# A change to a kernel

A Trainium2 kernel in Tile for eight cores. Each change is traced through the code before it is run; then its result is given, and at the end why.

## The inputs

From the reference program:

~~~python
kernel_name = 'mk_seq_preln_d1_jaxref_r8_70b0e6'
~~~

The reference program's inputs, by name, type and shape, before any split over the cores:

~~~text
L0_attn_x: bfloat16 [1, 1024, 256]
L0_attn_Wq: bfloat16 [256, 256]
L0_attn_bq: bfloat16 [256]
L0_attn_Wk: bfloat16 [256, 256]
L0_attn_bk: bfloat16 [256]
L0_attn_Wv: bfloat16 [256, 256]
L0_attn_bv: bfloat16 [256]
L0_attn_Wo: bfloat16 [256, 256]
L0_attn_bo: bfloat16 [256]
L0_ffn_gate_w: bfloat16 [256, 768]
L0_ffn_up_w: bfloat16 [256, 768]
L0_ffn_down_w: bfloat16 [768, 256]
L0_ffn_gate_scale: bfloat16 [768]
L0_ffn_up_scale: bfloat16 [768]
L0_ffn_down_scale: bfloat16 [256]
~~~

## The kernel

This version passes the check below.

~~~python
import numpy as np
import ml_dtypes
from contextlib import ExitStack
import concourse.bass as bass
from concourse import mybir
from concourse.libnrt import CoreAddress, get_dma_mask_from_physical, logical_to_physical_core_id
BF = mybir.dt.bfloat16
F32 = mybir.dt.float32
I16 = mybir.dt.int16
ALU = mybir.AluOpType
ACTF = mybir.ActivationFunctionType
NORM2_MAX = 240.0 ** 2
G8 = [list(range(8))]
ALL8 = ("core_a", "core_b", "hbm")
NH, E, FI = 16, 256, 768
def input_shard_spec():
    return {"L0_attn_x": (None, ALL8, None)}
def _const_tables():
    hm = np.zeros((128, 8, 128), np.float32)
    for p in range(128):
        hm[p, p // 16] = 1.0
    d = np.arange(128) % 16
    theta = np.power(10000.0, -(d // 2 * 2).astype(np.float64) / 16.0).astype(np.float32)
    sign = np.where(d % 2 == 0, -1.0, 1.0)
    slot = np.arange(128)
    per = []
    for r in range(8):
        mask = (slot[:, None] <= 8 * np.arange(16)[None, :] + r).astype(np.float64)
        ang = ((128 * r + slot)[None, :].astype(np.float32) * theta[:, None]).astype(np.float64)
        per.append(np.concatenate([np.cos(ang), np.sin(ang) * sign[:, None], mask], axis=1))
    b = lambda a: a.astype(ml_dtypes.bfloat16)
    cen = (np.eye(256) - 1.0 / 256).reshape(2, 128, 256).transpose(1, 0, 2).reshape(128, 512)
    shm = np.where(np.arange(1031)[None, :] - 7 <= 8 * slot[:, None], 0.0, -1e30)
    return b(shm), b(np.concatenate([hm.reshape(128, 1024), cen], axis=1)), b(np.concatenate(per, axis=0))
def kernel(tc, ins, outs):
    nc = tc.nc
    out = outs[0]
    shm_np, hm_np, tab_np = _const_tables()
    shm_d = nc.inline_tensor(shm_np, name="shifted_mask")
    hm_d = nc.inline_tensor(hm_np, name="head_tab")
    tab_d = nc.inline_tensor(tab_np, name="core_tab")
    V, S, P, G, SP = nc.vector, nc.scalar, nc.tensor, nc.gpsimd, nc.sync
    with ExitStack() as st:
        sb = st.enter_context(tc.sbuf_pool(name="sb", bufs=1))
        ps = st.enter_context(tc.psum_pool(name="ps", bufs=1))
        T = lambda shape, dt, name: sb.tile(shape, dt, name=name)
        B = lambda bank, shape, dt, name, off=0: ps.tile(shape, dt, name=name, offset=2048 * bank + off)
        st.enter_context(tc.manual_schedule())
        x_sb = T([128, E], BF, "x_sb"); xs = T([128, 2, E], BF, "xs"); xq_sb = T([128, 2, E], BF, "xq_sb"); bob = T([128, E], BF, "bob")
        tab = T([128, 272], BF, "tab"); ident = T([128, 128], BF, "ident"); hmc = T([128, 1536], BF, "hmc")
        hmx = hmc[:, 0:1024].rearrange("p (h q) -> p h q", h=8)
        cen = hmc[:, 1024:1536].rearrange("p (t e) -> p t e", t=2)
        wk = T([128, 2, E], BF, "wk"); wq = T([128, 2, E], BF, "wq")
        wv = T([128, 2, E], BF, "wv"); wo = T([128, 2, E], BF, "wo")
        brow = T([128, 3, E], BF, "brow"); brs = T([128, 2, E], BF, "brs"); scl = T([128, 384], BF, "scl"); uscol = T([128, 1], BF, "uscol"); usb = T([128, 1], F32, "usb")
        fw = T([128, 768], BF, "fw")
        wt = lambda n: ins[n][:, :].rearrange("(t p) e -> p t e", p=128)
        row = lambda n: ins[n][:].rearrange("(o f) -> o f", o=1)
        V.memset(brow[:], 0.0)
        SP.dma_start(out=x_sb[:], in_=ins["L0_attn_x"][0])
        SP.dma_start(out=bob[:], in_=row("L0_attn_bo").broadcast_to([128, E]))
        S.dma_start(out=wq[:], in_=wt("L0_attn_Wq"))
        S.dma_start(out=wk[:], in_=wt("L0_attn_Wk"))
        for i, b in enumerate(("bq", "bk", "bv")):
            G.dma_start(out=brow[0:1, i, :], in_=row("L0_attn_" + b))
        pid = SP.partition_id()
        S.dma_start(out=wv[:], in_=wt("L0_attn_Wv"))
        SP.dma_start(out=tab[:], in_=tab_d[bass.ds(pid * 128, 128), :])
        SP.dma_start(out=hmc[:], in_=hm_d[:, :])
        SP.dma_start(out=wo[:], in_=wt("L0_attn_Wo"))
        ti = SP.snap(pid * 3 // 4)
        SP.dma_start(out=fw[:, 0:256].rearrange("p (k c) -> p k c", k=2), in_=wt("L0_ffn_gate_w").rearrange("p k (t c) -> t p k c", t=6)[bass.ds(ti, 1)].rearrange("o p k c -> (o p) k c"))
        SP.dma_start(out=fw[:, 256:512].rearrange("p (k c) -> p k c", k=2), in_=wt("L0_ffn_up_w").rearrange("p k (t c) -> t p k c", t=6)[bass.ds(ti, 1)].rearrange("o p k c -> (o p) k c"))
        SP.dma_start(out=fw[:, 512:768], in_=ins["L0_ffn_down_w"][bass.ds(ti * 128, 128), :])
        SP.dma_start(out=scl[:, 0:128], in_=row("L0_ffn_gate_scale")[:, bass.ds(ti * 128, 128)].broadcast_to([128, 128]))
        SP.dma_start(out=uscol[:], in_=ins["L0_ffn_up_scale"][bass.ds(ti * 128, 128)].rearrange("(f o) -> f o", o=1))
        SP.dma_start(out=scl[:, 128:384], in_=row("L0_ffn_down_scale").broadcast_to([128, E]))
        mask = tab[:, 256:272]
        negm = T([128, 1024], BF, "negm")
        dz = T([128, 512], BF, "dz"); V.memset(dz[:], 0.0)
        mhalf = T([128, 1], F32, "mhalf"); V.memset(mhalf[:], -0.5)
        dum = T([128, 1], F32, "dum")
        S.activation(dum[:], mhalf[:], ACTF.Exp)
        onef = T([128, 128], BF, "onef"); V.memset(onef[:], 1.0)
        ones = onef[0:1, :]
        G.affine_select(out=ident[:], in_=onef[:], compare_op=ALU.is_equal, fill=0.0, base=0, pattern=[[-1, 128]], channel_multiplier=1)
        vp = T([128, NH, 17], BF, "vp")
        V.memset(vp[:, :, 16:17], 1.0)
        Pt = [T([128, 8, 128], BF, "P%d" % R) for R in range(8)]
        V.memset(Pt[4][:, :, 0:64], 0.0)
        V.memset(brs[:], 0.0)
        for R in (1, 2, 3):
            V.memset(Pt[R][:, :, 0:16 * R], 0.0)
        dmy = B(7, [128, 512], F32, "dmy")
        def spin(n, w=512, d=None):
            for _ in range(n):
                P.matmul((d or dmy)[:, 0:w], lhsT=dz[:, 0:128], rhs=dz[:, 0:w], start=True, stop=True)
        def ln_stats(src, nm):
            stt = T([128, 6], F32, nm + "s"); mv = T([128, 2], F32, nm + "mv")
            ve = T([128, 1], F32, nm + "ve"); rs = T([128, 1], F32, nm + "rs")
            V.bn_stats(stt[:], src)
            V.bn_aggr(mv[:], stt[:])
            V.tensor_scalar(ve[:], mv[:, 1:2], 1e-5, None, ALU.add)
            G.tensor_tensor(rs[:], ve[:], mhalf[:], ALU.pow)
            return mv, rs
        def ln_apply(dst, src, st_):
            V.tensor_scalar(dst, src, st_[0][:, 0:1], st_[1][:], ALU.subtract, ALU.mult)
        swp = lambda ap: ap.rearrange("p (i s) -> p i s", s=2)[:, :, ::-1]
        def w_transpose(p, w, t):
            for k in range(2):
                P.transpose(p[:, k, :], w[:, t, k * 128:(k + 1) * 128], ident[:])
        def bias_mm(p, bi, half):
            for s in range(2):
                P.matmul(p[:, s, :], lhsT=(brs if s else brow)[:, bi, half * 128:half * 128 + 128], rhs=onef[:], start=(s == 0), stop=False, skip_group_check=True)
        def proj(p, wT, half):
            for s in range(2):
                for k in range(2):
                    P.matmul(p[:, s, :], lhsT=wT[half][s][:, k, :], rhs=xnT[:, k, :], start=False, stop=(k == 1), skip_group_check=True)
        kg = [T([128, 8, 128], BF, "kg%d" % i) for i in range(2)]
        qg = [T([128, 128], BF, "qg%d" % i) for i in range(2)]
        vg = T([128, 8, NH * 17], BF, "vg")
        wgl = T([128, 8, 768], BF, "wgl")
        ng = T([128, 8, 32], BF, "ng")
        ccm = tc.collective(replica_groups=G8, shared_outs=[xq_sb[:], kg[0][0:64], kg[0][64:128], qg[0][:], qg[1][:], kg[1][:], vg[:], ng[:], wgl[:]], sems=8)
        cc = ccm.__enter__()
        sems = cc.sems
        arriving = {}
        def bcast(i, dst, src, **kw):
            inc, dsts = arriving.get(i, (0, []))
            arriving[i] = (inc + cc.remote_dma_broadcast_einops(dst, src, remote_sem=sems[i], **kw), dsts + [dst])
        def acquire(i):
            cc.wait_inc(sems[i], arriving[i][0], acquire=arriving[i][1])
        wTs = {n: [[T([128, 2, 128], BF, "%sT%d%d" % (n, t, s)) for s in range(2)] for t in range(2)] for n in ("wq", "wk")}
        def evac_half(n, t, p):
            S.copy(wTs[n][t][0][:], p[:])
            S.copy(wTs[n][t][1][:].rearrange("p k (i s) -> p k i s", s=2), p[:].rearrange("p k (i s) -> p k i s", s=2)[:, :, :, ::-1])
        spin(5)
        stk = ln_stats(x_sb[:], "lnk")
        xn = T([128, E], BF, "xn"); xnT = T([128, 2, 128], BF, "xnT")
        for R in (7, 6):
            G.memset(Pt[R][:, :, 0:16 * R], 0.0)
        ln_apply(xn[:], x_sb[:], stk)
        V.tensor_copy(brs[0:1].rearrange("p k (i s) -> p (k i) s", s=2), swp(brow[0:1, 0:2, :].rearrange("p k f -> p (k f)")))
        pwT = [B(i, [128, 2, 128], BF, "pw%d" % i) for i in range(4)]
        wl = (("wq", 0, wq), ("wk", 0, wk), ("wq", 1, wq), ("wk", 1, wk))
        def w_prep(i):
            n, t, w = wl[i]
            w_transpose(pwT[i], w, t)
            evac_half(n, t, pwT[i])
        w_prep(0)
        spin(1, 256)
        w_prep(1)
        w_prep(2)
        pq = [B(4, [128, 2, 128], F32, "pq0"), B(0, [128, 2, 128], F32, "pq1")]
        pk = [B(5, [128, 2, 128], F32, "pk0"), B(1, [128, 2, 128], F32, "pk1")]
        xp = B(6, [128, 2, 128], BF, "xp")
        for k in range(2):
            P.transpose(xp[:, k, :], xn[:, k * 128:(k + 1) * 128], ident[:])
        sxb = T([128, 1], F32, "sxb"); mxb = T([128, 1], F32, "mxb")
        V.scalar_tensor_tensor(xs[:, 0, :], x_sb[:], 1.0, bob[:], ALU.mult, ALU.add, accum_out=sxb[:])
        V.tensor_copy(xnT[:], xp[:])
        V.tensor_scalar(mxb[:], sxb[:], 1.0 / E, None, ALU.mult)
        V.tensor_scalar(xs[:, 1, :], xs[:, 0, :], mxb[:], None, ALU.subtract)
        bcast(0, xq_sb[:].rearrange("p t e -> p (t e)"), xs[:].rearrange("p t e -> p (t e)"), rearrange="R (c S) f -> S (R c) f", sizes={"c": 16, "S": 8})
        fe = T([128, 768], BF, "fe"); fq = T([128, 768], BF, "fq")
        w_prep(3)
        bias_mm(pq[0], 0, 0)
        bias_mm(pk[0], 1, 0)
        kT = [T([128, 128], BF, "kT%d" % i) for i in range(2)]
        qs = [T([128, 8, 16], BF, "qs%d" % i) for i in range(2)]
        t_ = {}
        def rmul(p, nm):
            t_[nm] = T([128, 2, 128], BF, "r" + nm)
            V.tensor_tensor(t_[nm][:], p[:], tab[:, 0:256].rearrange("p (s q) -> p s q", s=2), ALU.mult)
        def radd(dst, nm):
            r = (lambda ap: ap.rearrange("p (c s) -> p c s", s=8)) if nm[0] == "q" else (lambda ap: ap)
            V.tensor_tensor(dst, r(t_[nm][:, 0, :]), r(t_[nm][:, 1, :]), ALU.add)
        A2A = dict(rearrange="R p (S c) -> S p (R c)", sizes={"S": 8, "c": 16})
        qbd = [[T([128, 4, 128], BF, "qbd%d%d" % (i, g)) for g in range(2)] for i in range(2)]
        def expand(half):
            for hg in range(2):
                V.tensor_tensor(qbd[half][hg][:], qg[half][:].unsqueeze(1).broadcast_to([128, 4, 128]), hmx[:, 4 * hg:4 * hg + 4, :], ALU.mult)
        proj(pq[0], wTs["wq"], 0)
        rmul(pq[0], "q0")
        proj(pk[0], wTs["wk"], 0)
        rmul(pk[0], "k0")
        radd(qs[0][:].rearrange("p s c -> p c s"), "q0")
        radd(kT[0][:], "k0")
        bcast(1, qg[0][:], qs[0][:].rearrange("p s c -> p (s c)"), **A2A)
        for i, rows in enumerate((slice(0, 64), slice(64, 128))):
            bcast(2 + i, kg[0][rows], kT[0][rows, :], repeat="R p f -> S p R f")
        wvT = T([128, 2, E], BF, "wvT"); woT = T([128, 2, E], BF, "woT"); woc = T([128, 2, E], BF, "woc")
        pwv = B(6, [128, 2, 2, 128], BF, "pwv")
        for t in range(2):
            w_transpose(pwv[:, t], wv, t)
        S.copy(wvT[:].rearrange("p k (t f) -> p t k f", t=2), pwv[:])
        bias_mm(pq[1], 0, 1)
        bias_mm(pk[1], 1, 1)
        proj(pq[1], wTs["wq"], 1)
        rmul(pq[1], "q1")
        proj(pk[1], wTs["wk"], 1)
        rmul(pk[1], "k1")
        acquire(1)
        expand(0)
        pwo = B(2, [128, 2, 2, 128], BF, "pwo"); pwc = B(6, [128, 2, E], F32, "pwc")
        for t in range(2):
            w_transpose(pwo[:, t], wo, t)
        S.copy(woT[:].rearrange("p k (t f) -> p t k f", t=2), pwo[:])
        pv = B(7, [128, E], F32, "pv")
        P.matmul(pv[:], lhsT=onef[:], rhs=brow[:, 2, :], start=True, stop=False)
        for k in range(2):
            P.matmul(pv[:], lhsT=xnT[:, k, :], rhs=wvT[:, k, :], start=False, stop=(k == 1))
        for k in range(2):
            for t in range(2):
                P.matmul(pwc[:, k, :], lhsT=wo[:, t, k * 128:(k + 1) * 128], rhs=cen[:, t, :], start=(t == 0), stop=(t == 1))
        S.copy(vp[:, :, 0:16], pv[:].rearrange("p (h d) -> p h d", d=16))
        S.copy(woc[:], pwc[:])
        bcast(0, vg[:], vp[:].rearrange("p h d -> p (h d)"), repeat="R p f -> S p R f")
        radd(qs[1][:].rearrange("p s c -> p c s"), "q1")
        radd(kT[1][:], "k1")
        bcast(7, qg[1][:], qs[1][:].rearrange("p s c -> p (s c)"), **A2A)
        bcast(4, kg[1][:], kT[1][:], repeat="R p f -> S p R f")
        G.memset(Pt[5][:, :, 0:80], 0.0)
        nrm = T([128, 32], BF, "nrm"); sq = [T([128, 128], BF, "sq%d" % i) for i in range(4)]
        for i, v in enumerate((kT[0][:], kT[1][:], qs[0][:].rearrange("p s c -> p (s c)"), qs[1][:].rearrange("p s c -> p (s c)"))):
            G.tensor_tensor(sq[i][:], v, v, ALU.mult)
        V.tensor_scalar(fe[:].bitcast(I16), fw[:].bitcast(I16), 0x7F80, None, ALU.bitwise_and)
        V.tensor_scalar(fe[:], fe[:], 2.0 ** -6, 24.0, ALU.max, ALU.mult)
        G.tensor_copy(usb[:], uscol[:])
        xbc = xq_sb[:, 1, :]
        def x_bo(p):
            P.matmul(p, lhsT=ident[:], rhs=xq_sb[:, 0, :], start=True, stop=True)
        po = [B(6, [128, 8, 17], F32, "po0"), None]
        def po_zero(half):
            P.matmul(po[half][:].rearrange("p h d -> p (h d)"), lhsT=dz[:, 0:128], rhs=dz[:, 0:136], start=True, stop=True)
        f2 = lambda t: t[:, 0:256].rearrange("p (k c) -> p k c", k=2)
        round_ops = [
            lambda: V.tensor_tensor(fw[:], fw[:], fe[:], ALU.add),
            lambda: (G.tensor_tensor(fw[:, 0:256], fw[:, 0:256], fe[:, 0:256], ALU.subtract),
                     G.tensor_tensor(fw[:, 512:768], fw[:, 512:768], fe[:, 512:768], ALU.subtract),
                     G.tensor_tensor(fq[:, 256:512], fw[:, 256:512], fe[:, 256:512], ALU.subtract)),
            lambda: V.tensor_tensor(f2(fq), f2(fw), scl[:, 0:128].unsqueeze(1).broadcast_to([128, 2, 128]), ALU.mult),
            lambda: V.scalar_tensor_tensor(fq[:, 512:768], fw[:, 512:768], usb[:], scl[:, 128:384], ALU.mult, ALU.mult),
        ]
        chunks = [(0, c) for c in ((4,), (0,), (1, 7), (2, 6), (3, 5))] + [(1, c) for c in ((0,), (1, 7), (2, 6), (3, 5), (4,))]
        SLB = (4, 2, 0)
        sviews = {}
        def smm(c):
            half, Rs = chunks[c]
            one = Rs == (4,)
            Sp = B(SLB[c % 3], [128, 2, 256 if one else 512], F32, "S%d" % c)
            off = 0
            views = []
            for R in Rs:
                w = 128 - 16 * R
                for hg in range(2):
                    P.matmul(Sp[:, hg, off:off + 4 * w].rearrange("p (h q) -> p h q", h=4), lhsT=kg[half][:, R, :],
                             rhs=qbd[half][hg][:, :, 16 * R:], start=c != 9 or hg == 0, stop=True, skip_group_check=c == 9)
                for hg in range(2 if c == 9 else 0):
                    P.matmul(Sp[:, hg, off:off + 4 * w].rearrange("p (h q) -> p h q", h=4)[:, :, 0:16], lhsT=ident[:], rhs=mneg[:], start=False, stop=True, skip_group_check=True)
                views.append((R, Sp[:, :, off:off + 4 * w].rearrange("p g (h q) -> p g h q", h=4)))
                off += 4 * w
            sviews[c] = views
        def smm_split(c, hg):
            R, rows = chunks[c][1][0], slice(0, 128 if hg else 64)
            w = 128 - 16 * R
            Sp = B(SLB[c] + hg, [128, 4, w], F32, "S%d%d" % (c, hg))
            P.matmul(Sp[:], lhsT=kg[0][rows, R, :], rhs=qbd[0][hg][rows, :, 16 * R:], start=True, stop=True)
            sviews[c, hg] = Sp
        def exps_split(c, hg):
            R = chunks[c][1][0]
            S.activation(Pt[R][:, 4 * hg:4 * hg + 4, 16 * R:], sviews[c, hg][:], ACTF.Exp, scale=0.25)
        def exps(c):
            for R, v in sviews[c]:
                S.activation(Pt[R][:, :, 16 * R:].rearrange("p (g h) q -> p g h q", g=2), v, ACTF.Exp, scale=0.25)
        def masks(c):
            for R in chunks[c][1]:
                dg = Pt[R][:, :, 16 * R:16 * R + 16]
                V.tensor_tensor(dg, dg, mask.unsqueeze(1).broadcast_to([128, 8, 16]), ALU.mult)
        def scores(c):
            smm(c); exps(c); masks(c)
        def pvs(c):
            half, Rs = chunks[c]
            for R in Rs:
                for h in range(8):
                    P.matmul(po[half][:, h, :], lhsT=Pt[R][:, h, :], rhs=vg[:, R, (half * 8 + h) * 17:(half * 8 + h + 1) * 17],
                             start=False, stop=True, skip_group_check=True)
        oT = T([128, 2, 128], BF, "oT")
        def safe_attention():
            sm = T([128, 1024], F32, "sm"); pb = T([128, 1024], BF, "pb"); pbT = T([128, 8, 128], BF, "pbT")
            rm = T([128, 1], F32, "rm"); nb = T([128, 1], F32, "nb")
            for half in range(2):
                pof = B(4, [128, 8, 17], F32, "pof%d" % half)
                P.matmul(pof[:].rearrange("p h d -> p (h d)"), lhsT=dz[:, 0:128], rhs=dz[:, 0:136], start=True, stop=True)
                for h in range(8):
                    Sf = B(0, [128, 1024], F32, "Sf%d%d" % (half, h))
                    for b in range(2):
                        P.matmul(Sf[:, 512 * b:512 * b + 512], lhsT=qbd[half][h // 4][:, h % 4, :],
                                 rhs=kg[half][:, 4 * b:4 * b + 4, :].rearrange("p r k -> p (r k)"), start=True, stop=True)
                    for b in range(2):
                        V.tensor_tensor(sm[:, 512 * b:512 * b + 512], Sf[:, 512 * b:512 * b + 512], negm[:, 512 * b:512 * b + 512], ALU.add)
                    V.tensor_reduce(rm[:], sm[:], mybir.AxisListType.X, ALU.max)
                    V.tensor_scalar(nb[:], rm[:], -0.25, None, ALU.mult)
                    S.activation(pb[:], sm[:], ACTF.Exp, bias=nb[:], scale=0.25)
                    ptf = B(2, [128, 8, 128], BF, "ptf%d%d" % (half, h))
                    for R in range(8):
                        P.transpose(ptf[:, R, :], pb[:, 128 * R:128 * R + 128], ident[:])
                    V.tensor_copy(pbT[:], ptf[:])
                    for R in range(8):
                        P.matmul(pof[:, h, :], lhsT=pbT[:, R, :], rhs=vg[:, R, (half * 8 + h) * 17:(half * 8 + h + 1) * 17],
                                 start=False, stop=True, skip_group_check=True)
                rd = T([128, 8], F32, "rdf%d" % half); on = T([128, 8, 16], BF, "onf%d" % half)
                V.reciprocal(rd[:], pof[:, :, 16])
                V.tensor_tensor(on[:], pof[:, :, 0:16], rd[:].unsqueeze(2).broadcast_to([128, 8, 16]), ALU.mult)
                opf = B(2, [128, 128], BF, "opf%d" % half)
                P.transpose(opf[:], on[:].rearrange("p h d -> p (h d)"), ident[:])
                V.tensor_copy(oT[:, half, :], opf[:])
            for i in (None, 0, 1):
                x1c(i)
                x1cc(i)
                x1(0, i)
                x1(1, i)
        def normalise(half):
            rd = T([128, 8], F32, "rd%d" % half); on = T([128, 8, 16], BF, "on%d" % half)
            V.reciprocal(rd[:], po[half][:, :, 16])
            V.tensor_tensor(on[:], po[half][:, :, 0:16], rd[:].unsqueeze(2).broadcast_to([128, 8, 16]), ALU.mult)
            return on
        def o_transpose(half, on):
            P.transpose(op[half], on[:].rearrange("p h d -> p (h d)"), ident[:])
            V.tensor_copy(oT[:, half, :], op[half])
        mneg = T([128, 4, 16], BF, "mneg")
        acquire(2)
        smm_split(0, 0)
        smm_split(1, 0)
        exps_split(0, 0)
        exps_split(1, 0)
        acquire(3)
        smm_split(0, 1)
        smm_split(1, 1)
        exps_split(0, 1)
        exps_split(1, 1)
        po_zero(0)
        smm(2)
        masks(0)
        round_ops[0]()
        masks(1)
        pn = B(7, [128, 32], F32, "pn")
        for i in range(4):
            P.matmul(pn[:, 8 * i:8 * i + 8], lhsT=sq[i][:], rhs=hmx[:, :, 0], start=True, stop=True)
        V.tensor_copy(nrm[:], pn[:])
        bcast(5, ng[:], nrm[:], repeat="R p f -> S p R f")
        acquire(7)
        expand(1)
        round_ops[1]()
        smm(3)
        exps(2)
        V.memset(negm[0:1, 0:1], 0.0)
        SP.dma_start(out=negm[:], in_=shm_d[:, bass.ds(7 - pid, 1024)])
        acquire(0)
        pvs(0)
        smm(4)
        exps(3)
        masks(2)
        pvs(1)
        acquire(4)
        smm(5)
        exps(4)
        pvs(2)
        smm(6)
        exps(5)
        masks(3)
        acquire(5)
        nm = T([128, 32], BF, "nm"); nmx = T([16, 2], F32, "nmx"); okf = T([16, 1], BF, "okf"); thr = T([16, 1], F32, "thr")
        flag = T([1, 1], mybir.dt.int32, "flag")
        V.memset(thr[:], NORM2_MAX)
        G.tensor_scalar(mneg[:], mask.unsqueeze(1).broadcast_to([128, 4, 16]), 1.0, 1e30, ALU.subtract, ALU.mult)
        V.tensor_reduce(nm[:], ng[:].rearrange("p r c -> p c r"), mybir.AxisListType.X, ALU.max)
        round_ops[2]()
        round_ops[3]()
        bcast(6, wgl[:], fq[:], repeat="R p f -> S p R f")
        exps(6)
        ptn = B(7, [16, 2, 128], BF, "ptn")
        for i in range(2):
            P.transpose(ptn[:, i, :], nm[:, 16 * i:16 * i + 16], ident[:])
        masks(4)
        V.tensor_reduce(nmx[:], ptn[:], mybir.AxisListType.X, ALU.max)
        V.scalar_tensor_tensor(okf[:], nmx[:, 0:1], nmx[:, 1:2], thr[:], ALU.mult, ALU.is_le)
        pvs(3)
        smm(7)
        exps(7)
        pvs(4)
        pfl = B(7, [1, 1], F32, "pfl")
        P.matmul(pfl[:], lhsT=okf[:], rhs=onef[0:16, 0:1], start=True, stop=True)
        V.tensor_copy(flag[:], pfl[:])
        on0 = normalise(0)
        masks(5)
        smm(8)
        exps(8)
        po[1] = B(7, [128, 8, 17], F32, "po1")
        po_zero(1)
        t6 = B(6, [128, 512], F32, "t6")
        op = [t6[:, 256:320].bitcast(BF), None]
        pvs(5)
        masks(6)
        o_transpose(0, on0)
        acquire(6)
        ccm.__exit__(None, None, None)
        yg = T([128, 8, E], BF, "yg")
        cc2 = st.enter_context(tc.collective(replica_groups=G8, shared_outs=[yg[:]], sems=3))
        smm(9)
        exps(9)
        pvs(6)
        masks(7)
        pvs(7)
        masks(8)
        pvs(8)
        pvs(9)
        pcc = B(3, [128, 512], F32, "pcc")
        pc = B(5, [128, 2, 128], F32, "pc")
        pw = [t6[:, 0:128], None]
        V.memset(pcc[:, 256:257], (256 * 1e-5) ** 0.5)
        on1 = normalise(1)
        def x1c(half):
            for k in range(2):
                cols = slice(k * 128, k * 128 + 128)
                if half is None:
                    P.matmul(pc[:, k, :], lhsT=xq_sb[:, 1, cols], rhs=ident[:], start=k == 0, stop=True, skip_group_check=True)
                else:
                    P.matmul(pc[:, k, :], lhsT=woc[:, half, cols], rhs=oT[:, half, :], start=False, stop=True, skip_group_check=True)
        def x1cc(half):
            if half is None:
                P.matmul(pcc[:, 0:256], lhsT=ident[:], rhs=xq_sb[:, 1, :], start=True, stop=True, skip_group_check=True)
            else:
                P.matmul(pcc[:, 0:256], lhsT=oT[:, half, :], rhs=woc[:, half, :], start=False, stop=True, skip_group_check=True)
        def x1(c, half):
            cols = slice(c * 128, c * 128 + 128)
            if half is None:
                P.matmul(pw[c], lhsT=ident[:], rhs=xq_sb[:, 0, cols], start=True, stop=True, skip_group_check=True)
            else:
                P.matmul(pw[c], lhsT=oT[:, half, :], rhs=woT[:, half, cols], start=False, stop=True, skip_group_check=True)
        for i in (None, 0):
            x1c(i)
        for i in (None, 0):
            x1cc(i)
        for i in (None, 0):
            x1(0, i)
        op[1] = B(4, [128, 128], BF, "op1")[:]
        o_transpose(1, on1)
        pw[1] = B(7, [128, 128], F32, "pwb")[:]
        for i in (None, 0):
            x1(1, i)
        fl = nc.values_load(flag[:], engines=[mybir.EngineType.PE, mybir.EngineType.Activation, mybir.EngineType.DVE, mybir.EngineType.Pool], min_val=0, max_val=16)
        x1c(1)
        x1cc(1)
        for c in range(2):
            x1(c, 1)
        y = T([128, E], BF, "y")
        def ffn(x):
            S.activation(dum[:], mhalf[:], ACTF.Silu)
            spin(1, 512, B(1, [128, 512], F32, "dmy2" + x))
            hT = T([128, 2, 128], BF, "hT" + x)
            for k in range(2):
                V.tensor_copy(hT[:, k, :], pc[:, k, :])
            sq2 = T([128, 257], BF, "sq2" + x); ve2 = T([128, 1], F32, "ve2" + x); rs2 = T([128, 1], F32, "rs2" + x)
            S.activation(sq2[:], pcc[:, 0:257], ACTF.Square, scale=1.0 / 16, accum_out=ve2[:])
            G.tensor_tensor(rs2[:], ve2[:], mhalf[:], ALU.pow)
            wsl = (wgl[:, 0:1], wgl[:, 2:4], wgl[:, 4:7:2], wgl[:, 7:8])
            fbank = tbank = (2, 0, 1, 4)
            pgu = [B(fbank[g], [128, 2, w.shape[1], 128], F32, "pgu%d" % g + x) for g, w in enumerate(wsl)]
            for gs in ((0, 1), (2,), (3,)):
                for k in range(2):
                    for g in gs:
                        for u in range(2):
                            P.matmul(pgu[g][:, u], lhsT=hT[:, k, :], rhs=wsl[g][:, :, u * 256 + k * 128:u * 256 + (k + 1) * 128], start=(k == 0 and u == 0), stop=True, skip_group_check=True)
            sgs, pfs = [], []
            for g, w in enumerate(wsl):
                n = w.shape[1]
                sg = T([128, n, 128], F32, "sg%d" % g + x); f = T([128, n, 128], BF, "f%d" % g + x)
                S.activation(sg[:], pgu[g][:, 0], ACTF.Silu, scale=rs2[:])
                V.scalar_tensor_tensor(f[:], pgu[g][:, 1], rs2[:], sg[:], ALU.mult, ALU.mult)
                sgs.append(f)
            def f_transpose(g):
                n = wsl[g].shape[1]
                pf = B(tbank[g], [128, n, 128], BF, "pf%d" % g + x); fT = T([128, n, 128], BF, "fT%d" % g + x)
                for t in range(n):
                    P.transpose(pf[:, t, :], sgs[g][:, t, :], ident[:])
                (S.copy if g < 3 else V.tensor_copy)(fT[:], pf[:])
                pfs.append(fT)
            def down(g):
                for t in range(wsl[g].shape[1]):
                    for c in range(2):
                        P.matmul(pw[c], lhsT=pfs[g][:, t, :], rhs=wsl[g][:, t, 512 + 128 * c:640 + 128 * c], start=False, stop=True, skip_group_check=True)
            f_transpose(0)
            f_transpose(1)
            f_transpose(2)
            down(0)
            f_transpose(3)
            down(1)
            down(2)
            down(3)
            V.tensor_copy(y[:, 0:128], pw[0])
            S.copy(y[:, 128:256], pw[1])
        with tc.If(fl < 16, preferred_fallthrough_block=False) as cmp:
            safe_attention()
            ffn("s")
        with cmp.Else():
            ffn("f")
        cut = (0, 48, 96, 128)
        eng = mybir.EngineType
        for arm in tc.SwitchCoreId([eng.Pool, eng.SP], n=512):
            rank = arm.logical % 8
            phys = [logical_to_physical_core_id(arm.logical - rank + r, arm.node_id_4) for r in range(8)]
            if rank:
                to = CoreAddress.from_physical(phys[0])
                for a in range(3):
                    rows = slice(cut[a], cut[a + 1])
                    cc2.remote_dma(yg[rows, rank, :], y[rows, :], remote_sem=cc2.sems[a], pid=to.pnc, routing_id=to.rid,
                                   dma_engine_mask=get_dma_mask_from_physical(phys[rank], phys[0]))
            else:
                cc2.wait_entry_barrier(synchronizes=[yg[:]])
                own = out[0].rearrange("(j r) e -> j r e", r=8)
                SP.dma_start(out=own[:, 0, :], in_=y[:])
                n = sum(get_dma_mask_from_physical(p, phys[0]).bit_count() for p in phys[1:])
                for a in range(3):
                    rows = slice(cut[a], cut[a + 1])
                    cc2.wait_inc(cc2.sems[a], n, acquire=[yg[rows]])
                    SP.dma_start(out=own[rows, 1:8, :], in_=yg[rows, 1:8, :])
~~~

## The check

Each version is built for the chip and then run in the instruction-level simulator with its race detector on. The run must end, and the outputs must be finite and agree with the reference within bounds. A version can fail by a data race, a semaphore race, a deadlock, NaN or inf, wrong values, a read of memory that it has not written, or a refusal by the build. The simulator fills memory that was never written with NaN and refuses most reads of bytes that still belong to an earlier tile. Tile gives a tile its slot at its first write; tiles of one tag take their slots in the order in which the code first writes them, while other ready work may be reordered; a deadlock over slots is found when the kernel is built.

## Change 1, to the kernel above

~~~diff
--- before.py
+++ after.py
@@ -119,9 +119,9 @@
         kg = [T([128, 8, 128], BF, "kg%d" % i) for i in range(2)]
         qg = [T([128, 128], BF, "qg%d" % i) for i in range(2)]
         vg = T([128, 8, NH * 17], BF, "vg")
-        wgl = T([128, 8, 768], BF, "wgl")
+        gug = T([128, 8, 512], BF, "gug"); o1g = T([128, 8, 256], BF, "o1g"); dng = T([128, 8, E], BF, "dng")
         ng = T([128, 8, 32], BF, "ng")
-        ccm = tc.collective(replica_groups=G8, shared_outs=[xq_sb[:], kg[0][0:64], kg[0][64:128], qg[0][:], qg[1][:], kg[1][:], vg[:], ng[:], wgl[:]], sems=8)
+        ccm = tc.collective(replica_groups=G8, shared_outs=[xq_sb[:], kg[0][0:64], kg[0][64:128], qg[0][:], qg[1][:], kg[1][:], vg[:], ng[:], gug[:], o1g[:], dng[:]], sems=9)
         cc = ccm.__enter__()
         sems = cc.sems
         arriving = {}
@@ -215,12 +215,12 @@
                 P.matmul(pwc[:, k, :], lhsT=wo[:, t, k * 128:(k + 1) * 128], rhs=cen[:, t, :], start=(t == 0), stop=(t == 1))
         S.copy(vp[:, :, 0:16], pv[:].rearrange("p (h d) -> p h d", d=16))
         S.copy(woc[:], pwc[:])
+        G.memset(Pt[5][:, :, 0:80], 0.0)
         bcast(0, vg[:], vp[:].rearrange("p h d -> p (h d)"), repeat="R p f -> S p R f")
         radd(qs[1][:].rearrange("p s c -> p c s"), "q1")
         radd(kT[1][:], "k1")
         bcast(7, qg[1][:], qs[1][:].rearrange("p s c -> p (s c)"), **A2A)
         bcast(4, kg[1][:], kT[1][:], repeat="R p f -> S p R f")
-        G.memset(Pt[5][:, :, 0:80], 0.0)
         nrm = T([128, 32], BF, "nrm"); sq = [T([128, 128], BF, "sq%d" % i) for i in range(4)]
         for i, v in enumerate((kT[0][:], kT[1][:], qs[0][:].rearrange("p s c -> p (s c)"), qs[1][:].rearrange("p s c -> p (s c)"))):
             G.tensor_tensor(sq[i][:], v, v, ALU.mult)
@@ -237,13 +237,26 @@
         round_ops = [
             lambda: V.tensor_tensor(fw[:], fw[:], fe[:], ALU.add),
             lambda: (G.tensor_tensor(fw[:, 0:256], fw[:, 0:256], fe[:, 0:256], ALU.subtract),
-                     G.tensor_tensor(fw[:, 512:768], fw[:, 512:768], fe[:, 512:768], ALU.subtract),
-                     G.tensor_tensor(fq[:, 256:512], fw[:, 256:512], fe[:, 256:512], ALU.subtract)),
+                     G.tensor_tensor(fq[:, 256:512], fw[:, 256:512], fe[:, 256:512], ALU.subtract),
+                     G.tensor_tensor(fw[:, 512:768], fw[:, 512:768], fe[:, 512:768], ALU.subtract)),
             lambda: V.tensor_tensor(f2(fq), f2(fw), scl[:, 0:128].unsqueeze(1).broadcast_to([128, 2, 128]), ALU.mult),
             lambda: V.scalar_tensor_tensor(fq[:, 512:768], fw[:, 512:768], usb[:], scl[:, 128:384], ALU.mult, ALU.mult),
         ]
         chunks = [(0, c) for c in ((4,), (0,), (1, 7), (2, 6), (3, 5))] + [(1, c) for c in ((0,), (1, 7), (2, 6), (3, 5), (4,))]
         SLB = (4, 2, 0)
+        wocT = T([128, 2, 128], BF, "wocT"); o1w = T([128, 256], BF, "o1w")
+        def woc_transposed():
+            pt = B(7, [128, 2, 128], F32, "pwocT")
+            for k in range(2):
+                for t in range(2):
+                    P.matmul(pt[:, k, :], lhsT=cen[:, t, k * 128:(k + 1) * 128], rhs=wo[:, t, 128:256], start=(t == 0), stop=(t == 1))
+            V.tensor_copy(wocT[:], pt[:])
+        def o1_weights():
+            pt = B(7, [128, 256], F32, "po1w")
+            for u in range(2):
+                for k in range(2):
+                    P.matmul(pt[:, u * 128:u * 128 + 128], lhsT=wocT[:, k, :], rhs=fq[:, u * 256 + k * 128:u * 256 + (k + 1) * 128], start=(k == 0), stop=(k == 1))
+            V.tensor_copy(o1w[:], pt[:])
         sviews = {}
         def smm(c):
             half, Rs = chunks[c]
@@ -290,36 +303,41 @@
             sm = T([128, 1024], F32, "sm"); pb = T([128, 1024], BF, "pb"); pbT = T([128, 8, 128], BF, "pbT")
             rm = T([128, 1], F32, "rm"); nb = T([128, 1], F32, "nb")
             for half in range(2):
-                pof = B(4, [128, 8, 17], F32, "pof%d" % half)
-                P.matmul(pof[:].rearrange("p h d -> p (h d)"), lhsT=dz[:, 0:128], rhs=dz[:, 0:136], start=True, stop=True)
+                pof = pgb[3][:, 0:136].rearrange("p (h d) -> p h d", h=8)
+                P.matmul(pgb[3][:, 0:136], lhsT=dz[:, 0:128], rhs=dz[:, 0:136], start=True, stop=True)
                 for h in range(8):
-                    Sf = B(0, [128, 1024], F32, "Sf%d%d" % (half, h))
                     for b in range(2):
-                        P.matmul(Sf[:, 512 * b:512 * b + 512], lhsT=qbd[half][h // 4][:, h % 4, :],
+                        P.matmul(pgb[1 + b][:], lhsT=qbd[half][h // 4][:, h % 4, :],
                                  rhs=kg[half][:, 4 * b:4 * b + 4, :].rearrange("p r k -> p (r k)"), start=True, stop=True)
                     for b in range(2):
-                        V.tensor_tensor(sm[:, 512 * b:512 * b + 512], Sf[:, 512 * b:512 * b + 512], negm[:, 512 * b:512 * b + 512], ALU.add)
+                        V.tensor_tensor(sm[:, 512 * b:512 * b + 512], pgb[1 + b][:], negm[:, 512 * b:512 * b + 512], ALU.add)
                     V.tensor_reduce(rm[:], sm[:], mybir.AxisListType.X, ALU.max)
                     V.tensor_scalar(nb[:], rm[:], -0.25, None, ALU.mult)
                     S.activation(pb[:], sm[:], ACTF.Exp, bias=nb[:], scale=0.25)
-                    ptf = B(2, [128, 8, 128], BF, "ptf%d%d" % (half, h))
+                    ptf = pgb[0][:].bitcast(BF).rearrange("p (r k) -> p r k", r=8)
                     for R in range(8):
                         P.transpose(ptf[:, R, :], pb[:, 128 * R:128 * R + 128], ident[:])
-                    V.tensor_copy(pbT[:], ptf[:])
+                    V.tensor_copy(pbT[:], ptf)
                     for R in range(8):
                         P.matmul(pof[:, h, :], lhsT=pbT[:, R, :], rhs=vg[:, R, (half * 8 + h) * 17:(half * 8 + h + 1) * 17],
                                  start=False, stop=True, skip_group_check=True)
                 rd = T([128, 8], F32, "rdf%d" % half); on = T([128, 8, 16], BF, "onf%d" % half)
                 V.reciprocal(rd[:], pof[:, :, 16])
                 V.tensor_tensor(on[:], pof[:, :, 0:16], rd[:].unsqueeze(2).broadcast_to([128, 8, 16]), ALU.mult)
-                opf = B(2, [128, 128], BF, "opf%d" % half)
-                P.transpose(opf[:], on[:].rearrange("p h d -> p (h d)"), ident[:])
-                V.tensor_copy(oT[:, half, :], opf[:])
+                opf = pgb[0][:, 0:64].bitcast(BF)
+                P.transpose(opf, on[:].rearrange("p h d -> p (h d)"), ident[:])
+                V.tensor_copy(oT[:, half, :], opf)
             for i in (None, 0, 1):
-                x1c(i)
+                if i != 1:
+                    x1c(i)
                 x1cc(i)
                 x1(0, i)
                 x1(1, i)
+            h_copy()
+            for g in range(4):
+                gu_base(g)
+                gu_o1(g)
+            stats()
         def normalise(half):
             rd = T([128, 8], F32, "rd%d" % half); on = T([128, 8, 16], BF, "on%d" % half)
             V.reciprocal(rd[:], po[half][:, :, 16])
@@ -341,9 +359,13 @@
         exps_split(1, 1)
         po_zero(0)
         smm(2)
+        woc_transposed()
         masks(0)
         round_ops[0]()
         masks(1)
+        round_ops[1]()
+        smm(3)
+        exps(2)
         pn = B(7, [128, 32], F32, "pn")
         for i in range(4):
             P.matmul(pn[:, 8 * i:8 * i + 8], lhsT=sq[i][:], rhs=hmx[:, :, 0], start=True, stop=True)
@@ -351,9 +373,6 @@
         bcast(5, ng[:], nrm[:], repeat="R p f -> S p R f")
         acquire(7)
         expand(1)
-        round_ops[1]()
-        smm(3)
-        exps(2)
         V.memset(negm[0:1, 0:1], 0.0)
         SP.dma_start(out=negm[:], in_=shm_d[:, bass.ds(7 - pid, 1024)])
         acquire(0)
@@ -361,10 +380,14 @@
         smm(4)
         exps(3)
         masks(2)
+        round_ops[2]()
+        bcast(6, gug[:], fq[:, 0:512], repeat="R p f -> S p R f")
         pvs(1)
         acquire(4)
         smm(5)
         exps(4)
+        o1_weights()
+        bcast(6, o1g[:], o1w[:], repeat="R p f -> S p R f")
         pvs(2)
         smm(6)
         exps(5)
@@ -375,9 +398,8 @@
         V.memset(thr[:], NORM2_MAX)
         G.tensor_scalar(mneg[:], mask.unsqueeze(1).broadcast_to([128, 4, 16]), 1.0, 1e30, ALU.subtract, ALU.mult)
         V.tensor_reduce(nm[:], ng[:].rearrange("p r c -> p c r"), mybir.AxisListType.X, ALU.max)
-        round_ops[2]()
         round_ops[3]()
-        bcast(6, wgl[:], fq[:], repeat="R p f -> S p R f")
+        bcast(8, dng[:], fq[:, 512:768], repeat="R p f -> S p R f")
         exps(6)
         ptn = B(7, [16, 2, 128], BF, "ptn")
         for i in range(2):
@@ -385,6 +407,8 @@
         masks(4)
         V.tensor_reduce(nmx[:], ptn[:], mybir.AxisListType.X, ALU.max)
         V.scalar_tensor_tensor(okf[:], nmx[:, 0:1], nmx[:, 1:2], thr[:], ALU.mult, ALU.is_le)
+        masks(5)
+        masks(6)
         pvs(3)
         smm(7)
         exps(7)
@@ -393,33 +417,26 @@
         P.matmul(pfl[:], lhsT=okf[:], rhs=onef[0:16, 0:1], start=True, stop=True)
         V.tensor_copy(flag[:], pfl[:])
         on0 = normalise(0)
-        masks(5)
         smm(8)
         exps(8)
+        smm(9)
         po[1] = B(7, [128, 8, 17], F32, "po1")
         po_zero(1)
         t6 = B(6, [128, 512], F32, "t6")
-        op = [t6[:, 256:320].bitcast(BF), None]
+        op = [t6[:, 256:320].bitcast(BF), t6[:, 320:384].bitcast(BF)]
         pvs(5)
-        masks(6)
+        pvs(6)
+        masks(7)
         o_transpose(0, on0)
         acquire(6)
+        acquire(8)
         ccm.__exit__(None, None, None)
         yg = T([128, 8, E], BF, "yg")
         cc2 = st.enter_context(tc.collective(replica_groups=G8, shared_outs=[yg[:]], sems=3))
-        smm(9)
         exps(9)
-        pvs(6)
-        masks(7)
-        pvs(7)
-        masks(8)
-        pvs(8)
-        pvs(9)
         pcc = B(3, [128, 512], F32, "pcc")
         pc = B(5, [128, 2, 128], F32, "pc")
         pw = [t6[:, 0:128], None]
-        V.memset(pcc[:, 256:257], (256 * 1e-5) ** 0.5)
-        on1 = normalise(1)
         def x1c(half):
             for k in range(2):
                 cols = slice(k * 128, k * 128 + 128)
@@ -438,58 +455,74 @@
                 P.matmul(pw[c], lhsT=ident[:], rhs=xq_sb[:, 0, cols], start=True, stop=True, skip_group_check=True)
             else:
                 P.matmul(pw[c], lhsT=oT[:, half, :], rhs=woT[:, half, cols], start=False, stop=True, skip_group_check=True)
-        for i in (None, 0):
-            x1c(i)
-        for i in (None, 0):
-            x1cc(i)
-        for i in (None, 0):
-            x1(0, i)
-        op[1] = B(4, [128, 128], BF, "op1")[:]
+        hT = T([128, 2, 128], BF, "hT")
+        slots = (slice(0, 1), slice(2, 4), slice(4, 7, 2), slice(7, 8))
+        width = (1, 2, 2, 1)
+        tbank = (2, 0, 1, 4)
+        pgb = [B(bank, [128, 512], F32, "pgu%d" % g) for g, bank in enumerate(tbank)]
+        pgu = [pgb[g][:, 0:256 * n].rearrange("p (u n c) -> p u n c", u=2, n=n) for g, n in enumerate(width)]
+        sq2 = T([128, 257], BF, "sq2"); ve2 = T([128, 1], F32, "ve2"); rs2 = T([128, 1], F32, "rs2")
+        def h_copy():
+            for k in range(2):
+                V.tensor_copy(hT[:, k, :], pc[:, k, :])
+        def gu_base(g):
+            for k in range(2):
+                for u in range(2):
+                    P.matmul(pgu[g][:, u], lhsT=hT[:, k, :], rhs=gug[:, slots[g], u * 256 + k * 128:u * 256 + (k + 1) * 128], start=(k == 0 and u == 0), stop=True, skip_group_check=True)
+        def gu_o1(g):
+            for u in range(2):
+                P.matmul(pgu[g][:, u], lhsT=oT[:, 1, :], rhs=o1g[:, slots[g], u * 128:u * 128 + 128], start=False, stop=True, skip_group_check=True)
+        def stats():
+            S.activation(sq2[:], pcc[:, 0:257], ACTF.Square, scale=1.0 / 16, accum_out=ve2[:])
+            G.tensor_tensor(rs2[:], ve2[:], mhalf[:], ALU.pow)
+        V.memset(pcc[:, 256:257], (256 * 1e-5) ** 0.5)
+        x1c(None)
+        pvs(7)
+        masks(8)
+        x1c(0)
+        pvs(8)
+        h_copy()
+        pvs(9)
+        on1 = normalise(1)
+        S.activation(dum[:], mhalf[:], ACTF.Silu)
+        gu_base(0)
+        gu_base(1)
         o_transpose(1, on1)
+        x1cc(None)
+        x1cc(0)
+        gu_base(3)
+        x1cc(1)
+        stats()
+        gu_o1(0)
+        gu_o1(1)
+        gu_base(2)
+        gu_o1(2)
+        gu_o1(3)
         pw[1] = B(7, [128, 128], F32, "pwb")[:]
-        for i in (None, 0):
-            x1(1, i)
+        for c in range(2):
+            for i in (None, 0, 1):
+                x1(c, i)
         fl = nc.values_load(flag[:], engines=[mybir.EngineType.PE, mybir.EngineType.Activation, mybir.EngineType.DVE, mybir.EngineType.Pool], min_val=0, max_val=16)
-        x1c(1)
-        x1cc(1)
-        for c in range(2):
-            x1(c, 1)
         y = T([128, E], BF, "y")
         def ffn(x):
-            S.activation(dum[:], mhalf[:], ACTF.Silu)
-            spin(1, 512, B(1, [128, 512], F32, "dmy2" + x))
-            hT = T([128, 2, 128], BF, "hT" + x)
-            for k in range(2):
-                V.tensor_copy(hT[:, k, :], pc[:, k, :])
-            sq2 = T([128, 257], BF, "sq2" + x); ve2 = T([128, 1], F32, "ve2" + x); rs2 = T([128, 1], F32, "rs2" + x)
-            S.activation(sq2[:], pcc[:, 0:257], ACTF.Square, scale=1.0 / 16, accum_out=ve2[:])
-            G.tensor_tensor(rs2[:], ve2[:], mhalf[:], ALU.pow)
-            wsl = (wgl[:, 0:1], wgl[:, 2:4], wgl[:, 4:7:2], wgl[:, 7:8])
-            fbank = tbank = (2, 0, 1, 4)
-            pgu = [B(fbank[g], [128, 2, w.shape[1], 128], F32, "pgu%d" % g + x) for g, w in enumerate(wsl)]
-            for gs in ((0, 1), (2,), (3,)):
-                for k in range(2):
-                    for g in gs:
-                        for u in range(2):
-                            P.matmul(pgu[g][:, u], lhsT=hT[:, k, :], rhs=wsl[g][:, :, u * 256 + k * 128:u * 256 + (k + 1) * 128], start=(k == 0 and u == 0), stop=True, skip_group_check=True)
             sgs, pfs = [], []
-            for g, w in enumerate(wsl):
-                n = w.shape[1]
+            for g, n in enumerate(width):
                 sg = T([128, n, 128], F32, "sg%d" % g + x); f = T([128, n, 128], BF, "f%d" % g + x)
                 S.activation(sg[:], pgu[g][:, 0], ACTF.Silu, scale=rs2[:])
                 V.scalar_tensor_tensor(f[:], pgu[g][:, 1], rs2[:], sg[:], ALU.mult, ALU.mult)
                 sgs.append(f)
             def f_transpose(g):
-                n = wsl[g].shape[1]
-                pf = B(tbank[g], [128, n, 128], BF, "pf%d" % g + x); fT = T([128, n, 128], BF, "fT%d" % g + x)
+                n = width[g]
+                pf = pgb[g][:, 0:64 * n].bitcast(BF).rearrange("p (n c) -> p n c", n=n); fT = T([128, n, 128], BF, "fT%d" % g + x)
                 for t in range(n):
                     P.transpose(pf[:, t, :], sgs[g][:, t, :], ident[:])
-                (S.copy if g < 3 else V.tensor_copy)(fT[:], pf[:])
+                (S.copy if g < 3 else V.tensor_copy)(fT[:], pf)
                 pfs.append(fT)
             def down(g):
-                for t in range(wsl[g].shape[1]):
+                wd = dng[:, slots[g], :]
+                for t in range(width[g]):
                     for c in range(2):
-                        P.matmul(pw[c], lhsT=pfs[g][:, t, :], rhs=wsl[g][:, t, 512 + 128 * c:640 + 128 * c], start=False, stop=True, skip_group_check=True)
+                        P.matmul(pw[c], lhsT=pfs[g][:, t, :], rhs=wd[:, t, 128 * c:128 + 128 * c], start=False, stop=True, skip_group_check=True)
             f_transpose(0)
             f_transpose(1)
             f_transpose(2)
~~~

### Trace

1. Hunks in order.
   - `wgl` becomes `gug` [128,8,512], `o1g` [128,8,256] and `dng` [128,8,256]; sems go from 8 to 9.
   - `G.memset(Pt[5]...)` moves ahead of `bcast(0, vg...)`.
   - `round_ops[1]` swaps two Pool operations. `woc_transposed` and `o1_weights` are new, both in bank 7.
   - `safe_attention` uses views of `pgb`, skips `x1c(1)`, and calls `h_copy`, `gu_base`, `gu_o1` and `stats`.
   - `round_ops[1]`, `smm(3)` and `exps(2)` move before `pn`; `round_ops[2]` moves up. `bcast(6)` is issued twice and `bcast(8)` is new.
   - `masks(5)`, `masks(6)` and `smm(9)` move up; `op[1]` goes into `t6` (bank 6).
   - The tail is reordered. `pgb` takes banks 2, 0, 1, 4, and `hT`, `sq2`, `ve2`, `rs2` move out of `ffn`.

2. Algebra of the new path. `woc[in,k,e]` is the sum over o of wo[o,in]·cen[o,e]. `woc_transposed` uses `lhsT=cen[:, t, k cols]` and `rhs=wo[:, t, 128:256]`, giving [e in block k, in of half 1], the transpose of `woc[:,1,:]`. `o1_weights` contracts e with `fq[:, u*256+k*128 : ...]`, giving [in, c] at column u*128. `gu_o1` contracts in with `oT[:,1,:]`. That is the removed `x1c(1)` term carried through the gate and up weights. `rs2` is applied afterwards and `pcc` still receives all three terms through `x1cc(1)`. The only added error is a bf16 rounding of `wocT` and `o1w`, comparable to the removed rounding of `hT`.

3. Are the operands of `o1_weights` written first? `fq[:,256:512]` comes from `round_ops[1]` on Pool, and `fq[:,0:256]` from `round_ops[2]` on Vector, which follows `masks(2)`. Both precede `o1_weights()` in the code. `wo` and `hmc` were loaded and already used for `pwc`. `wocT` was copied out just after `smm(2)`. `round_ops[3]` writes columns 512:768 while the first broadcast reads 0:512, so the bytes are disjoint.

4. Semaphore 6 carries two broadcasts. `bcast` adds both increments into `arriving[6]` and appends both destinations; the only wait, `acquire(6)`, comes after both and asks for the total. No partial value is used. Semaphore 8 has its own `acquire(8)` before `ccm.__exit__`, and index 8 fits `sems=9`. `gu_base`, `gu_o1` and `down` all come after these waits.

5. Bank 7 in turn, after the unread `dmy` of `spin`: `pv` (read by the `vp` copy), `pwocT` (read into `wocT`), `pn` (into `nrm`), `po1w` (into `o1w`), `ptn` (reduced), `pfl` (into `flag`), `po1` (read by `normalise(1)`), `pwb`. Each read stands before the next first write. In `pwocT`, k=1's `start=True` clears the bank's bits, but k=0's group is already finished and its data stays.

6. Score banks with `SLB[c % 3]`: c=2 takes 0-1, c=3 takes 4-5, c=4 takes 2-3, c=5 bank 0, c=6 takes 4-5, c=7 takes 2-3, c=8 takes 0-1, c=9 bank 4. `smm(9)` follows `exps(6)`, which drained bank 4, and `mneg` is written before `exps(6)`. Then `pgb[0]` (bank 2) follows `exps(7)`, `pgb[1]` and `pgb[2]` (0, 1) follow `exps(8)`, and `pgb[3]` (4) follows `exps(9)`. `pc` in bank 5 and `pcc` in bank 3 meet no live tile.

7. Probability tiles. `masks(5)` touches `Pt[0]`, written by `exps(5)` after `pvs(1)` read it. `masks(6)` touches `Pt[1]` and `Pt[7]`, written by `exps(6)` after `pvs(2)`. `exps(7)` follows `pvs(3)`, and `masks(7)` precedes `pvs(7)`. `exps(8)` follows `pvs(4)`, and `masks(8)` precedes `pvs(8)`. Chunk 9 is masked through `mneg`. No half-0 reader sees half-1 data.

8. Accumulation bits in `pgb`. The Trainium skill's PSUM page states that a first matmul clears a whole bank's bits and that later ones overwrite where clear. In `gu_base(0)`, k=0,u=0 starts; k=0,u=1 finds clear bits and overwrites; k=1 adds twice; `gu_o1` adds. Width 2 fills 512 floats, exactly one bank; width 1 fills 256. No other start falls in these banks before Silu reads them.

9. `op[1]` in bank 6: does its transpose damage `pw[0]`? A transpose clears the bank's bits. On the fast path, however, `x1(0, None)` with `start=True` now comes after `o_transpose(1, on1)`, so nothing is open. `down` later adds onto set bits. Columns 320:384 and 0:128 are disjoint.

10. Queue cycles. PE runs `x1c(None)`, `pvs(7)`, `x1c(0)`, `pvs(8)`, then `pvs(9)`; Vector runs `masks(7)`, the oT copy, the memset, `masks(8)`, `h_copy`, `normalise(1)`. Each wait points backwards. On Pool, the broadcast of `o1w` waits for Vector's copy, which needs `smm(5)`'s predecessors and `acquire(4)`; every core issued that broadcast earlier. `mneg` follows on Pool and is first needed at `smm(9)`. `bcast(8)` waits for `round_ops[3]`, behind `acquire(5)`, whose senders ran before it. No loop closes.

11. `pf` is a bf16 view of `pgb[g]`, columns 0:64n. Does it overwrite gate values still being read? The transpose takes `sgs[g]`, written by the Vector operation that read `pgu[g][:,1]` and consumed the Silu of `pgu[g][:,0]`. Both reads finish first.

12. Names. `sq2 = T([128, 257], BF, "sq2")` repeats a name: the list `"sq%d" % i` already makes a `sq2` of [128,128]. Formerly the suffix `x` kept them apart. If the name serves as the tag, the two share one slot, sized to the larger. The old tile's last read is the `pn` matmul with `lhsT=sq[2][:]`; the new one's `T()` call and first write in `stats()` stand far behind it, and the old one is never read afterwards. A wait on that matmul is satisfiable. Whether the builder rejects a repeated name is not shown by the printed lines.

13. Safe arm: `pof` is 136 columns of bank 4, scores are in banks 0 and 1, `ptf` is 1024 bf16 values (2048 bytes) of bank 2. `x1c(None)` and `x1(c, None)` restart their accumulators, `gu_base` restarts the gate and up banks, and `pcc` column 256 survives because a start clears only bits.

14. Space: the shared weights grow from 12 KiB to 16 KiB per partition and `wocT` with `o1w` add 1 KiB, while the doubled `hT` and `sq2` tiles shrink; the total stays far below the limit.

15. Weighing: the riskiest access is the reused name `sq2`, closed by the early last read in the `pn` loop; next is `o1g` on the shared semaphore, closed by `acquire(6)` taking the summed count. No fault follows from the printed lines, so the forecast is a pass, with the repeated name as residual doubt.

Verdict before the run: it passes the check (chance of passing: 82 in 100).

### Result

The version passed the check.

## Why change 1 passed

A near version deadlocked:

~~~text
concourse.bass_interp.DeadlockException: Deadlock detected!
Tile pof0_694 (needed by I-695, InstMatmult from kernel.py::307) is waiting for a slot of tag 'offset=8192 bytes=2048 bufs=1 align_bytes=32' of pool 'ps' (bufs=1); all of that tag's slots are held by pgu3_578.
If the tiles on a line above must be live at the same time, raise bufs= for their tag or give some of them another tag.
If tiles on the same bytes must be live at the same time, give one of them other bytes, for example with offset= or a larger ring window.
Core 0, ins I-697, InstMatmult from kernel.py::311 deadlocked waiting for instruction I-695, InstMatmult from kernel.py::307 to start in instruction I-697
[cut]
~~~

From that version to this one:

~~~diff
--- before.py
+++ after.py
@@ -304,20 +304,19 @@
             rm = T([128, 1], F32, "rm"); nb = T([128, 1], F32, "nb")
             for half in range(2):
-                pof = B(4, [128, 8, 17], F32, "pof%d" % half)
-                P.matmul(pof[:].rearrange("p h d -> p (h d)"), lhsT=dz[:, 0:128], rhs=dz[:, 0:136], start=True, stop=True)
+                pof = pgb[3][:, 0:136].rearrange("p (h d) -> p h d", h=8)
+                P.matmul(pgb[3][:, 0:136], lhsT=dz[:, 0:128], rhs=dz[:, 0:136], start=True, stop=True)
                 for h in range(8):
-                    Sf = B(0, [128, 1024], F32, "Sf%d%d" % (half, h))
                     for b in range(2):
-                        P.matmul(Sf[:, 512 * b:512 * b + 512], lhsT=qbd[half][h // 4][:, h % 4, :],
+                        P.matmul(pgb[1 + b][:], lhsT=qbd[half][h // 4][:, h % 4, :],
                                  rhs=kg[half][:, 4 * b:4 * b + 4, :].rearrange("p r k -> p (r k)"), start=True, stop=True)
                     for b in range(2):
-                        V.tensor_tensor(sm[:, 512 * b:512 * b + 512], Sf[:, 512 * b:512 * b + 512], negm[:, 512 * b:512 * b + 512], ALU.add)
+                        V.tensor_tensor(sm[:, 512 * b:512 * b + 512], pgb[1 + b][:], negm[:, 512 * b:512 * b + 512], ALU.add)
                     V.tensor_reduce(rm[:], sm[:], mybir.AxisListType.X, ALU.max)
                     V.tensor_scalar(nb[:], rm[:], -0.25, None, ALU.mult)
                     S.activation(pb[:], sm[:], ACTF.Exp, bias=nb[:], scale=0.25)
-                    ptf = B(2, [128, 8, 128], BF, "ptf%d%d" % (half, h))
+                    ptf = pgb[0][:].bitcast(BF).rearrange("p (r k) -> p r k", r=8)
                     for R in range(8):
                         P.transpose(ptf[:, R, :], pb[:, 128 * R:128 * R + 128], ident[:])
-                    V.tensor_copy(pbT[:], ptf[:])
+                    V.tensor_copy(pbT[:], ptf)
                     for R in range(8):
                         P.matmul(pof[:, h, :], lhsT=pbT[:, R, :], rhs=vg[:, R, (half * 8 + h) * 17:(half * 8 + h + 1) * 17],
@@ -326,7 +325,7 @@
                 V.reciprocal(rd[:], pof[:, :, 16])
                 V.tensor_tensor(on[:], pof[:, :, 0:16], rd[:].unsqueeze(2).broadcast_to([128, 8, 16]), ALU.mult)
-                opf = B(2, [128, 128], BF, "opf%d" % half)
-                P.transpose(opf[:], on[:].rearrange("p h d -> p (h d)"), ident[:])
-                V.tensor_copy(oT[:, half, :], opf[:])
+                opf = pgb[0][:, 0:64].bitcast(BF)
+                P.transpose(opf, on[:].rearrange("p h d -> p (h d)"), ident[:])
+                V.tensor_copy(oT[:, half, :], opf)
             for i in (None, 0, 1):
                 if i != 1:
@@ -461,5 +460,6 @@
         width = (1, 2, 2, 1)
         tbank = (2, 0, 1, 4)
-        pgu = [B(tbank[g], [128, 2, n, 128], F32, "pgu%d" % g) for g, n in enumerate(width)]
+        pgb = [B(bank, [128, 512], F32, "pgu%d" % g) for g, bank in enumerate(tbank)]
+        pgu = [pgb[g][:, 0:256 * n].rearrange("p (u n c) -> p u n c", u=2, n=n) for g, n in enumerate(width)]
         sq2 = T([128, 257], BF, "sq2"); ve2 = T([128, 1], F32, "ve2"); rs2 = T([128, 1], F32, "rs2")
         def h_copy():
@@ -514,8 +514,8 @@
             def f_transpose(g):
                 n = width[g]
-                pf = B(tbank[g], [128, n, 128], BF, "pf%d" % g + x); fT = T([128, n, 128], BF, "fT%d" % g + x)
+                pf = pgb[g][:, 0:64 * n].bitcast(BF).rearrange("p (n c) -> p n c", n=n); fT = T([128, n, 128], BF, "fT%d" % g + x)
                 for t in range(n):
                     P.transpose(pf[:, t, :], sgs[g][:, t, :], ident[:])
-                (S.copy if g < 3 else V.tensor_copy)(fT[:], pf[:])
+                (S.copy if g < 3 else V.tensor_copy)(fT[:], pf)
                 pfs.append(fT)
             def down(g):
~~~

The riskiest place is the safe arm. `pgb` tiles are first written by `gu_base` before `tc.If`, and `ffn` reads them in both arms, so banks 2, 0, 1 and 4 stay held while `safe_attention` needs scratch there. The version keeps right by taking scratch as views of the held tiles: `pof = pgb[3][:, 0:136]...`, scores in `pgb[1 + b][:]`, `ptf` and `opf` in `pgb[0]`. No second slot is requested, and `gu_base` restarts each bank with `start=(k == 0 and u == 0)` before `stats()`.

The near version had `pof = B(4, [128, 8, 17], ...)`, a new tile at 2048*4 = 8192. The message names that: `pof0_694` waits for tag `offset=8192 bytes=2048`, whose only slot `pgu3_578` holds. The holder is still to be used in program order by `gu_base` and `ffn`, behind the matmul that waits, so it cannot be released. `Sf`, `ptf` and `opf` asked for banks of held tiles in the same way. The `pf` tiles in `f_transpose` also asked for those banks, but each comes after its own arm's last read of `pgu[g]`; for the safe arm's `pf`, only the Else arm's `ffn` reads the holder later in the code. Whether each alone would stop the build was not run.

The deciding rule comes from the message: a tile on bytes whose one slot is held by a tile still live must wait.

On a chip. No chip run of this version is shown, and a pass in the simulator leaves that open.

The trace in hindsight. The forecast was right. Step 13 came nearest: it placed the safe arm's scratch in banks 4, 0, 1 and 2 and noted the restarts, but did not ask whether `pgb` still held those slots. Step 11 closed only the overwrite order of `pf`.

Step 2, "the removed rounding of hT": `hT` is still a BF tile; only the half-1 term leaves it. The same step counts the rounding of `wocT` as added, but `woc`, which `x1c(1)` used, was a BF tile too; only the rounding of `o1w` is new. Step 6, "c=5 bank 0": chunk 5 is `(0,)`, so `Sp` is [128, 2, 512] F32, 4096 bytes, banks 0-1; the order argument survives. Step 8, "No other start falls in these banks before Silu reads them", holds on the fast path only: in the safe arm the scratch matmuls and transposes start in all four `pgb` banks, and the second `gu_base` and `gu_o1` rebuild them. Step 15, "the riskiest access is the reused name `sq2`": it was slot lifetime across the arms.

Step 12 rested on a guess about names and tags; the pass settles that the build accepts the repeated `sq2`.

To carry over. When PSUM tiles are moved to be written before an If and used inside its arms, check every tile that an arm creates at the same bank offset: it needs to be a view of the held tile or lie in a free bank.
